# A change to a kernel

A Trainium2 kernel in Tile for eight cores. Each change is traced through the code before it is run; then its result is given, and at the end why.

## The inputs

From the reference program:

~~~python
kernel_name = 'mk_early_fusion_d1_tok_img1024_r4_20f143'
~~~

The reference program's inputs, by name, type and shape, before any split over the cores:

~~~text
x: bfloat16 [16, 256, 64, 2]
txt: bfloat16 [16, 128, 256]
L0_tok_log_dt: bfloat16 [256]
L0_tok_inv_A_real: bfloat16 [256, 64]
L0_tok_A_imag: bfloat16 [256, 64]
L0_tok_B_ri: bfloat16 [256, 64, 2]
L0_attn_rby: bfloat16 [3]
L0_attn_Wq: bfloat16 [256, 256]
L0_attn_bq: bfloat16 [256]
L0_attn_Wk: bfloat16 [256, 256]
L0_attn_bk: bfloat16 [256]
L0_attn_Wv: bfloat16 [256, 256]
L0_attn_bv: bfloat16 [256]
L0_attn_Wo: bfloat16 [256, 256]
L0_attn_bo: bfloat16 [256]
L0_attn_ln_gamma: bfloat16 [256]
L0_attn_ln_beta: bfloat16 [256]
L0_ffn_shared_up: bfloat16 [2, 128, 256]
L0_ffn_shared_down: bfloat16 [2, 256, 128]
L0_ffn_routed_up: bfloat16 [16, 128, 256]
L0_ffn_routed_down: bfloat16 [16, 256, 128]
L0_ffn_router_w: bfloat16 [16, 256]
~~~

## The kernel

This version passes the check below. Parts that the changes do not touch are left out, as marked.

~~~python
import math
import numpy as np
import concourse.bass as bass
import concourse.tile as tile
from concourse import mybir
from concourse.masks import make_identity
F32 = mybir.dt.float32
BF = mybir.dt.bfloat16
ACT = mybir.ActivationFunctionType
ALU = mybir.AluOpType
AX = mybir.AxisListType
ALL = ("core_a", "core_b", "hbm")
GROUPS = [list(range(8))]
S = 384
# ... lines 15 to 23 left out
def _pos_table():
# ... lines 25 to 31 left out
    t = pos[:, :, None] / den[None, None, :] / (2 * math.pi)
    return np.repeat(t, 2, axis=2).astype(np.float32)
MROW = np.zeros((128, 4), np.float32)
AMASK = np.where(np.arange(128) % 32 >= 16, 0x7FFF, 0xFFFF).astype(np.uint16).reshape(128, 1)
# ... lines 36 to 38 left out
def kernel(tc, ins, outs):
    nc = tc.nc
    out = outs[0]
    with (
        tc.sbuf_pool(name="const", bufs=1) as cp,
        tc.psum_pool(name="ps", bufs=2) as pp,
    ):
        with tc.sbuf_pool(name="early", bufs=1) as ep:
            st = _early(tc, nc, ins, cp, ep, pp)
        with tc.sbuf_pool(name="work", bufs=2, reuse_waits="tile") as wp:
            _late(tc, nc, out, cp, wp, pp, st)
def _early(tc, nc, ins, cp, ep, pp):
    V, A, G, T = nc.vector, nc.scalar, nc.gpsimd, nc.tensor
    def ps2(dtype=F32):
        if dtype == F32:
            return pp.tile([128, 2, 512], F32, tag="s", name="pss")
        return pp.tile([128, 2, 1024], BF, tag="s", name="psz")
    def psc():
        return pp.tile([128, 512], F32, tag="c", name="psc")
    def ps(dtype=F32):
        if dtype == F32:
            return pp.tile([128, 512], F32, tag="a", name="psa")
        return pp.tile([128, 1024], BF, tag="a", name="psb")
    idb = cp.tile([128, 128], BF, name="idb")
    make_identity(nc, idb[:])
    prm = ep.tile([16, 2, 128], BF, name="prm")
    nc.sync.dma_start(out=prm[:, 0, :], in_=ins["L0_tok_inv_A_real"][:, :].rearrange("(g h) n -> g (h n)", h=2))
    ldt = ep.tile([16, 2], BF, name="ldt")
    nc.sync.dma_start(out=ldt[:], in_=ins["L0_tok_log_dt"][:].rearrange("(g h) -> g h", h=2))
    nc.sync.dma_start(out=prm[:, 1, :], in_=ins["L0_tok_A_imag"][:, :].rearrange("(g h) n -> g (h n)", h=2))
    bri = ep.tile([16, 128, 2], BF, name="bri")
    nc.sync.dma_start(out=bri[:], in_=ins["L0_tok_B_ri"][:, :, :].rearrange("(g h) n r -> g (h n) r", h=2))
    ctn = ep.tile([128, 4, 128], BF, name="ctn")
    nc.sync.dma_start(out=ctn[:], in_=ins["x"][:, :, :, :].rearrange("c (m f) n r -> (c m) f (n r)", f=4))
    wrm = cp.tile([1, 2], F32, name="wrm")
    V.memset(wrm[:], 0.0)
    A.activation(wrm[:], wrm[:], ACT.Exp)
    wn = {}
    for nm in ("Wq", "Wk", "Wv", "Wo"):
        w = ep.tile([128, 2, 256], BF, name="n" + nm)
        nc.sync.dma_start(out=w[:], in_=ins["L0_attn_" + nm][:, :].rearrange("(o p) i -> p o i", p=128))
        wn[nm] = w
    bqn = ep.tile([8, 32], BF, name="bqn")
    nc.sync.dma_start(out=bqn[:], in_=ins["L0_attn_bq"][:].rearrange("(o d) -> o d", o=8))
    ams = cp.tile([128, 1], mybir.dt.uint16, name="ams")
    amsd = nc.inline_tensor(AMASK, name="amsd")
    nc.sync.dma_start(out=ams[:], in_=amsd[:, :])
    msk = cp.tile([128, 4], F32, name="msk")
    mskd = nc.inline_tensor(MROW, name="mskd")
    nc.sync.dma_start(out=msk[:], in_=mskd[:, :])
    rby = cp.tile([128, 3], BF, name="rby")
    nc.sync.dma_start(out=rby[:], in_=ins["L0_attn_rby"][:].partition_broadcast(128))
    t0 = ep.tile([128, 3, 256], F32, name="t0")
    post = nc.inline_tensor(_pos_table(), name="postab")
    nc.sync.dma_start(out=t0[:], in_=post[:, :, :])
    txt = cp.tile([128, 2, 256], BF, name="txt")
    nc.sync.dma_start(out=txt[:], in_=ins["txt"][:, :, :].rearrange("b p d -> p b d"))
    bc = {}
    for nm in ("bv", "bo", "ln_gamma", "ln_beta"):
        w = cp.tile([128, 256], BF, name="c" + nm)
        nc.sync.dma_start(out=w[:], in_=ins["L0_attn_" + nm][:].partition_broadcast(128))
        bc[nm] = w
    rwn = ep.tile([16, 256], BF, name="rwn")
    nc.sync.dma_start(out=rwn[:], in_=ins["L0_ffn_router_w"][:, :])
    upn = cp.tile([128, 18, 256], BF, name="upn")
    dnn = cp.tile([128, 18, 2, 128], BF, name="dnn")
    nc.sync.dma_start(out=upn[:, 0:2, :], in_=ins["L0_ffn_shared_up"][:, :, :].rearrange("r e h -> e r h"))
    nc.sync.dma_start(out=dnn[:, 0:2, :, :], in_=ins["L0_ffn_shared_down"][:, :, :].rearrange("r (u p) e -> p r u e", p=128))
    ruv = ins["L0_ffn_routed_up"][:, :, :].rearrange("r e h -> e r h")
    rdv = ins["L0_ffn_routed_down"][:, :, :].rearrange("r (u p) e -> p r u e", p=128)
    for q in range(4):
        nc.sync.dma_start(out=upn[:, 2 + 4 * q : 6 + 4 * q, :], in_=ruv[:, 4 * q : 4 * q + 4, :])
        nc.sync.dma_start(out=dnn[:, 2 + 4 * q : 6 + 4 * q, :, :], in_=rdv[:, 4 * q : 4 * q + 4, :, :])
    ldb = ep.tile([16, 2, 64], BF, name="ldb")
    G.tensor_copy(ldb[:], ldt[:].unsqueeze(2).to_broadcast([16, 2, 64]))
    pkp = ps2(BF)
    pin = [prm[:, 0, :], ldb[:].rearrange("g h n -> g (h n)"), prm[:, 1, :], bri[:, :, 0], bri[:, :, 1]]
    for i, ap in enumerate(pin):
        T.transpose(pkp[:, 0, 16 * i : 16 * i + 16], ap, idb[0:16, 0:16])
    pv = pkp[:, 0, 0:80].rearrange("p (a g) -> p a g", g=16)
    ex = ep.tile([128, 2, 16], F32, name="ex")
    A.activation(ex[:], pv[:, 0:2, :], ACT.Exp)
    B2 = ep.tile([128, 2, 16], F32, name="B2")
    A.mul(B2[:], pv[:, 3:5, :], 2.0)
    P = ep.tile([128, 2, 17, 16], F32, name="P")
    U = ep.tile([128, 2, 16], F32, name="U")
    sq = ep.tile([128, 2, 16], F32, name="sq")
    V.scalar_tensor_tensor(U[:, 0, :], ex[:, 0, :], -0.5, ex[:, 1, :], ALU.mult, ALU.mult)
    V.scalar_tensor_tensor(U[:, 1, :], pv[:, 2, :], 0.5, ex[:, 1, :], ALU.mult, ALU.mult)
    V.tensor_mul(sq[:], U[:], U[:])
    V.tensor_add(sq[:, 0, :], sq[:, 0, :], sq[:, 1, :])
    V.scalar_tensor_tensor(sq[:, 1, :], U[:, 0, :], -2.0, sq[:, 0, :], ALU.mult, ALU.add)
    V.tensor_scalar(sq[:, 1, :], sq[:, 1, :], 1.0, None, ALU.add)
    V.tensor_scalar(sq[:, 0, :], sq[:, 0, :], -1.0, 1.0, ALU.mult, ALU.add)
    V.reciprocal(sq[:, 1, :], sq[:, 1, :])
    V.tensor_mul(P[:, 0, 1, :], sq[:, 0, :], sq[:, 1, :])
    V.scalar_tensor_tensor(P[:, 1, 1, :], U[:, 1, :], 2.0, sq[:, 1, :], ALU.mult, ALU.mult)
    ctp = ps2(BF)
    cv = ctp[:].rearrange("p a f -> p (a f)")[:, 0:512].rearrange("p (r u f) -> p r u f", r=2, u=2)
    for r in range(2):
        for u in range(2):
            for h in range(2):
                T.transpose(cv[64 * h : 64 * h + 64, r, u, :], ctn[:, u * 2 + h, r::2], idb[:])
    ct = ep.tile([128, 16, 2, 16], BF, name="ct")
    for r in range(2):
        A.mul(
            ct[:, :, r, :].rearrange("p (m u) c -> p u m c", u=2),
            cv[:, r].rearrange("p u (c m) -> p u m c", c=16),
            1.0 - 2.0 * r,
        )
    Yb = ep.tile([128, 16, 2, 2, 4, 16], BF, name="Yb")
    G1 = ep.tile([128, 4, 16], F32, name="G1")
    G2 = ep.tile([128, 4, 2, 16], F32, name="G2")
    def products(eng, a, t):
        if t == 0:
            in1 = G1[:, a, :].unsqueeze(2).unsqueeze(3).to_broadcast([128, 16, 2, 16])
        else:
            in1 = G2[:, a].rearrange("p r g -> p g r").unsqueeze(3).to_broadcast([128, 16, 2, 16])
        return eng.tensor_mul(Yb[:, :, t, :, a, :], ct[:], in1)
    G.tensor_copy(G1[:, 0, :], B2[:, 0, :])
    G.tensor_copy(G2[:, 0, 1, :], B2[:, 1, :])
    G.tensor_scalar(G2[:, 0, 0, :], B2[:, 1, :], -1.0, None, ALU.mult)
    products(G, 0, 0)
    products(G, 0, 1)
    Pb = ep.tile([128, 2, 64, 16], BF, name="Pb")
    V.memset(Pb[:, 0, 0:1, :], 1.0)
# ... lines 165 to 171 stand in the diff
        zi = P[:, 1:2, n : n + 1, :].to_broadcast([128, 2, n, 16])
        V.tensor_mul(m1[:, :, 0:n, :], src, zr)
        V.tensor_mul(m2[:, :, 0:n, :], src, zi)
# ... lines 175 to 180 stand in the diff
    def zsq(o, z):
        q = zt[:, 0, 0]
        V.tensor_mul(q, z, z)
        V.scalar_tensor_tensor(o[:, 1, :], z[:, 0, :], 2.0, z[:, 1, :], ALU.mult, ALU.mult)
        V.tensor_sub(o[:, 0, :], q[:, 0, :], q[:, 1, :])
    def zmul(o, z, w, n):
        a, b_ = zt[:, 0, 0:n], zt[:, 1, 0:n]
        V.tensor_mul(a, z, w[:, 0:1, :].unsqueeze(1).to_broadcast([128, n, 2, 16]))
        V.tensor_mul(b_, z, w[:, 1:2, :].unsqueeze(1).to_broadcast([128, n, 2, 16]))
        V.tensor_sub(o[0], a[:, :, 0, :], b_[:, :, 1, :])
        V.tensor_add(o[1], a[:, :, 1, :], b_[:, :, 0, :])
    zsq(ZZ[:, 0], P[:, :, 16, :])
    zsq(ZZ[:, 1], ZZ[:, 0])
    zsq(ZZ[:, 2], ZZ[:, 1])
    zmul((ZZ[:, 3:4, 0, :], ZZ[:, 3:4, 1, :]), ZZ[:, 1:2], ZZ[:, 2], 1)
    zmul((G1[:, 1:4, :], G2[:, 1:4, 1, :]), ZZ[:, 1:4], B2[:], 3)
# ... lines 197 to 202 stand in the diff
    V.tensor_mul(b2[:], Pb[:, :, 1:32, :], z32[:, 1:2, :].unsqueeze(2).to_broadcast([128, 2, 31, 16]))
# ... lines 204 to 231 stand in the diff
        for c2 in range(2):
            for h in range(2):
                tot += cc.remote_dma_broadcast_einops(
                    hk[:, c2, h, :],
                    Ks[64 * h + c2 : 64 * h + 64 : 2].rearrange("p g b -> p (g b)"),
                    remote_sem=cc.sems[0],
                    rearrange="R (a S) (g b) -> S (R g) (a b)",
                    sizes={"a": 4, "g": 16, "b": 64},
# ... lines 240 to 263 stand in the diff
    gam = cp.tile([128, 256], F32, name="gam")
    G.tensor_scalar(gam[:], bc["ln_gamma"][:], scl[:, 3:4], None, ALU.mult)
    wT = {}
    for nm in ("Wk", "Wq"):
        w = cp.tile([128, 2, 16, 32], BF, name="t" + nm)
        if nm == "Wk":
            V.memset(w[:], 0.0)
        p = ps(BF)
        for o in range(2):
            for i in range(2):
                T.transpose(p[:, i * 256 + o * 128 : i * 256 + o * 128 + 128], wn[nm][:, o, i * 128 : i * 128 + 128], idb[:])
        for i in range(2):
            pv = p[:, i * 256 : i * 256 + 256].rearrange("p (h d) -> p h d", d=16)
            A.copy(w[:, i, :, 0:16], pv)
            if nm == "Wq":
                A.copy(w[:, i, :, 16:32], pv)
        wT[nm] = w
    for nm in ("Wv", "Wo"):
        w = cp.tile([128, 2, 256], BF, name="t" + nm)
        p = ps(BF)
        for o in range(2):
            for i in range(2):
                T.transpose(p[:, i * 256 + o * 128 : i * 256 + o * 128 + 128], wn[nm][:, o, i * 128 : i * 128 + 128], idb[:])
        A.copy(w[:].rearrange("p i o -> p (i o)"), p[:, 0:512])
        wT[nm] = w
    bq2 = ep.tile([8, 2, 2, 16], BF, name="bq2")
    G.tensor_copy(bq2[:], bqn[:].rearrange("o (h d) -> o h d", h=2).unsqueeze(2).to_broadcast([8, 2, 2, 16]))
    bcol = cp.tile([128, 4], F32, name="bcol")
    p = ps(BF)
    for u in range(2):
        T.transpose(p[64 * u : 64 * u + 64, 0:8], bq2[:].rearrange("o h r d -> o (h r d)"), idb[0:8, 0:8])
    for u in range(2):
        V.tensor_copy(bcol[64 * u : 64 * u + 64, :], p[64 * u : 64 * u + 64, u:8:2])
    onesb = cp.tile([128, 128], BF, name="onesb")
    V.memset(onesb[:], 1.0)
    hpw = cp.tile([128, 4], F32, name="hpw")
    G.memset(hpw[:, 0:3], -0.5)
    G.memset(hpw[:, 3:4], 0.5)
    wsq = ep.tile([128, 512], F32, name="wsq")
    wac = ep.tile([128, 1], F32, name="wac")
    wab = ep.tile([128, 1], BF, name="wab")
    cc1 = cp.tile([128, 1], F32, name="cc1")
    A.activation(wsq[:], wn["Wk"][:].rearrange("p o i -> p (o i)"), ACT.Square, accum_out=wac[:])
    V.tensor_scalar(wab[:], wac[:], 1.0 / 256.0, None, ALU.mult)
    p = ps()
    T.matmul(p[:, 0:1], lhsT=onesb[:], rhs=wab[:], start=True, stop=True)
    V.tensor_copy(cc1[:], p[:, 0:1])
    G.tensor_tensor(cc1[:], cc1[:], hpw[:, 3:4], ALU.pow)
    G.tensor_tensor(cc1[:], cc1[:], msk[:, 1:2], ALU.mult)
    rw = cp.tile([128, 2, 16], BF, name="rw")
    p = ps(BF)
    for i in range(2):
        T.transpose(p[:, 16 * i : 16 * i + 16], rwn[:, 128 * i : 128 * i + 128], idb[0:16, 0:16])
    V.tensor_copy(rw[:].rearrange("p i e -> p (i e)"), p[:, 0:32])
    sel = cp.tile([128, 16, 128], BF, name="sel")
    G.tensor_copy(sel[:], idb[:, 0:16].unsqueeze(2).to_broadcast([128, 16, 128]))
    return dict(
        txt=txt, hk=hk, pe=pe, pebo=pebo, bc=bc, scl=scl, gam=gam, wT=wT, bcol=bcol, cc1=cc1, rw=rw, upn=upn, dnn=dnn,
        idb=idb, onesb=onesb, hpw=hpw, msk=msk, ams=ams, sel=sel, ps=ps, ps2=ps2, psc=psc,
    )
def _late(tc, nc, out, cp, wp, pp, st_):
    V, A, G, T = nc.vector, nc.scalar, nc.gpsimd, nc.tensor
    txt, hk, pe, pebo, bc, scl, gam, wT, bcol, cc1, rw, upn, dnn, idb, onesb, hpw, msk, ams, sel, ps, ps2, psc = (
# ... lines 327 to 376 stand in the diff
                T.matmul(
                    kbp[:, g : g + 1],
                    lhsT=wT["Wk"][:, i, 4 * g : 4 * g + 4, :].rearrange("p h d -> p (h d)"),
                    rhs=xmb[:, i : i + 1],
                    start=(g == 0 and i == 0),
                    stop=(i == 1),
                    skip_group_check=True,
# ... lines 384 to 406 stand in the diff
                T.matmul(
# ... lines 408 to 414 stand in the diff
                ALU.mult,
# ... lines 416 to 423 stand in the diff
                sp = ps2()
                for d in range(2):
                    h = hp * 2 + d
# ... lines 427 to 434 stand in the diff
                V.reduce_max(mx[:, t, 2 * hp : 2 * hp + 2], sp[:, :, 0:S], axis=AX.X)
        ng = wp.tile([128, 3, 16], BF, name="ng", bufs=1)
        V.tensor_copy(ng[:], mx[:])
        np_ = ps(BF)
        for t in range(3):
            T.transpose(np_[0:16, t * 128 : t * 128 + 128], ng[:, t, :], idb[:])
# ... lines 441 to 650 stand in the diff
~~~

## The check

Each version is built for the chip and then run in the instruction-level simulator with its race detector on. The run must end, and the outputs must be finite and agree with the reference within bounds. A version can fail by a data race, a semaphore race, a deadlock, NaN or inf, wrong values, a read of memory that it has not written, or a refusal by the build. The simulator fills memory that was never written with NaN and refuses most reads of bytes that still belong to an earlier tile. Tile gives a tile its slot at its first write; tiles of one tag take their slots in the order in which the code first writes them, while other ready work may be reordered; a deadlock over slots is found when the kernel is built. The race detector takes semaphore waits and drains, with what follows from them, as order. Queue order serves between TensorE's matmuls and transposes, except in the row-tile case below; on another engine it does not order a compute instruction's write after an earlier compute instruction's read, whatever the distance. It also counts as data races, when nothing orders them, two engines on one PSUM bank and 32-partition quadrant, reads included; two matmuls from different row tiles of one tiling mode into one bank and quadrant; and two Pool instructions in which different Q7 cores both read or both write the same 16 partitions, the cores being counted from each operand's start partition. A wait on an engine's compute instruction covers its earlier compute instructions. Most reads of SBUF or PSUM bytes last written under another tensor's name are refused, padding included.

## Change 1, to the kernel above

~~~diff
--- before.py
+++ after.py
@@ -165,7 +165,7 @@
     V.memset(Pb[:, 1, 0:1, :], 0.0)
     m1 = ep.tile([128, 2, 16, 16], F32, name="m1")
     m2 = ep.tile([128, 2, 16, 16], F32, name="m2")
-    for k in range(5):
+    def level(k):
         n = 1 << k
         src = P[:, :, 1 : n + 1, :]
         zr = P[:, 0:1, n : n + 1, :].to_broadcast([128, 2, n, 16])
@@ -175,6 +175,8 @@
         dst = (P if n < 16 else Pb)[:, :, n + 1 : 2 * n + 1, :]
         V.tensor_sub(dst[:, 0], m1[:, 0, 0:n, :], m2[:, 1, 0:n, :])
         V.tensor_add(dst[:, 1], m1[:, 1, 0:n, :], m2[:, 0, 0:n, :])
+    for k in range(4):
+        level(k)
     A.copy(Pb[:, :, 1:17, :], P[:, :, 1:17, :])
     ZZ = ep.tile([128, 4, 2, 16], F32, name="ZZ")
     zt = ep.tile([128, 2, 3, 2, 16], F32, name="zt")
@@ -197,6 +199,7 @@
     V.tensor_scalar(G2[:, 1:4, 0, :], G2[:, 1:4, 1, :], -1.0, None, ALU.mult)
     z32 = ep.tile([128, 2, 16], BF, name="z32")
     V.tensor_copy(z32[:], ZZ[:, 0])
+    level(4)
     b1 = ep.tile([128, 2, 31, 16], BF, name="b1")
     b2 = ep.tile([128, 2, 31, 16], BF, name="b2")
     V.tensor_mul(b1[:], Pb[:, :, 1:32, :], z32[:, 0:1, :].unsqueeze(2).to_broadcast([128, 2, 31, 16]))
@@ -204,28 +207,33 @@
     V.tensor_sub(Pb[:, 0, 33:64], b1[:, 0], b2[:, 1])
     V.tensor_add(Pb[:, 1, 33:64], b1[:, 1], b2[:, 0])
     products(G, 1, 0)
-    products(V, 1, 1)
     products(V, 2, 0)
-    products(G, 2, 1)
     products(V, 3, 0)
+    products(G, 1, 1)
+    products(V, 2, 1)
     last = products(V, 3, 1)
     Ks = ep.tile([128, 16, 64], BF, name="Ks")
     kps = [ps2(), ps2()]
-    kvs = [k[:].rearrange("p a (g b) -> p (a g) b", b=64) for k in kps]
-    for u in range(2):
-        for g in range(8 * u, 8 * u + 8):
-            for q, (t, r, w) in enumerate(((0, 0, 0), (1, 1, 0), (0, 1, 1), (1, 0, 1))):
-                for h in range(2):
-                    r0 = 64 * h
-                    T.matmul(
-                        kvs[h][r0 : r0 + 64, g, :],
-                        lhsT=Yb[r0 : r0 + 64, g, t, r].rearrange("p a c -> p (a c)"),
-                        rhs=Pb[r0 : r0 + 64, w, :, g],
-                        start=(q == 0),
-                        stop=(q == 3),
-                    )
-        A.copy(Ks[0:64, 8 * u : 8 * u + 8], kvs[0][0:64, 8 * u : 8 * u + 8])
-        V.tensor_copy(Ks[64:128, 8 * u : 8 * u + 8], kvs[1][64:128, 8 * u : 8 * u + 8])
+    for t in range(2):
+        for u in range(2):
+            kv = kps[u][:].rearrange("p a (g b) -> p a g b", b=64)
+            for g in range(8):
+                for q, (t_, r, w) in enumerate(((0, 0, 0), (0, 1, 1), (1, 1, 0), (1, 0, 1))):
+                    if t_ != t:
+                        continue
+                    for h in range(2):
+                        r0 = 64 * h
+                        T.matmul(
+                            kv[r0 : r0 + 64, h, g, :],
+                            lhsT=Yb[r0 : r0 + 64, 8 * u + g, t, r].rearrange("p a c -> p (a c)"),
+                            rhs=Pb[r0 : r0 + 64, w, :, 8 * u + g],
+                            start=(q == 0 and g == 0),
+                            stop=(q == 3),
+                            skip_group_check=True,
+                        )
+            if t == 1:
+                A.copy(Ks[0:64, 8 * u : 8 * u + 8], kv[0:64, 0])
+                V.tensor_copy(Ks[64:128, 8 * u : 8 * u + 8], kv[64:128, 1])
     hk = cp.tile([128, 2, 2, 256], BF, name="hk")
     with tc.collective(replica_groups=GROUPS, shared_outs=[hk[:]], sems=1) as cc:
         tot = 0
@@ -240,24 +248,26 @@
                 ) or 16
         cc.wait_inc(cc.sems[0], tot, acquire=[hk[:]])
     scl = cp.tile([128, 8], F32, name="scl")
-    with tc.issue_after(last.ins):
-        V.tensor_scalar(scl[:, 0:1], rby[:, 2:3], 0.1 * math.sin(2.0 * math.pi * 0.25), 1.0, ALU.mult, ALU.add)
-        V.reciprocal(scl[:, 0:1], scl[:, 0:1])
-        V.tensor_scalar(scl[:, 1:2], rby[:, 0:1], 0.1, 1.0, ALU.mult, ALU.add)
-        V.scalar_tensor_tensor(scl[:, 2:3], rby[:, 1:2], 0.05, scl[:, 1:2], ALU.mult, ALU.add)
-        V.scalar_tensor_tensor(scl[:, 2:3], rby[:, 2:3], 0.15, scl[:, 2:3], ALU.mult, ALU.add)
-        V.tensor_scalar(scl[:, 2:3], scl[:, 2:3], 0.25, None, ALU.mult)
-        V.scalar_tensor_tensor(scl[:, 3:4], rby[:, 2:3], 0.05, scl[:, 1:2], ALU.mult, ALU.add)
-        V.tensor_scalar(scl[:, 4:5], rby[:, 1:2], 1e-6, 1e-5, ALU.mult, ALU.add)
-        V.tensor_scalar(scl[:, 5:6], rby[:, 2:3], 0.1 * math.sin(2.0 * math.pi * 0.5), 1.0, ALU.mult, ALU.add)
-        V.memset(scl[:, 6:7], 1e-5)
-        pe = cp.tile([128, 3, 256], F32, name="pe")
-        pebo = cp.tile([128, 3, 256], F32, name="pebo")
-        V.tensor_scalar(t0[:], t0[:], scl[:, 0:1], None, ALU.mult)
-        V.tensor_scalar(t0[:, :, 1::2], t0[:, :, 1::2], 0.25, None, ALU.add)
-        BIG = 12582912.0
-        V.tensor_scalar(pe[:], t0[:], BIG, BIG, ALU.add, ALU.subtract)
-        V.tensor_sub(t0[:], t0[:], pe[:])
+    G.tensor_scalar(scl[:, 0:1], rby[:, 2:3], 0.1 * math.sin(2.0 * math.pi * 0.25), 1.0, ALU.mult, ALU.add)
+    V.reciprocal(scl[:, 0:1], scl[:, 0:1])
+    G.tensor_scalar(scl[:, 1:2], rby[:, 0:1], 0.1, 1.0, ALU.mult, ALU.add)
+    G.tensor_scalar(scl[:, 7:8], rby[:, 1:2], 0.05, None, ALU.mult)
+    G.tensor_add(scl[:, 2:3], scl[:, 7:8], scl[:, 1:2])
+    G.tensor_scalar(scl[:, 7:8], rby[:, 2:3], 0.15, None, ALU.mult)
+    G.tensor_add(scl[:, 2:3], scl[:, 7:8], scl[:, 2:3])
+    G.tensor_scalar(scl[:, 2:3], scl[:, 2:3], 0.25, None, ALU.mult)
+    G.tensor_scalar(scl[:, 7:8], rby[:, 2:3], 0.05, None, ALU.mult)
+    G.tensor_add(scl[:, 3:4], scl[:, 7:8], scl[:, 1:2])
+    G.tensor_scalar(scl[:, 4:5], rby[:, 1:2], 1e-6, 1e-5, ALU.mult, ALU.add)
+    G.tensor_scalar(scl[:, 5:6], rby[:, 2:3], 0.1 * math.sin(2.0 * math.pi * 0.5), 1.0, ALU.mult, ALU.add)
+    G.memset(scl[:, 6:7], 1e-5)
+    pe = cp.tile([128, 3, 256], F32, name="pe")
+    pebo = cp.tile([128, 3, 256], F32, name="pebo")
+    G.tensor_scalar(t0[:], t0[:], scl[:, 0:1], None, ALU.mult)
+    G.tensor_scalar(t0[:, :, 1::2], t0[:, :, 1::2], 0.25, None, ALU.add)
+    BIG = 12582912.0
+    G.tensor_scalar(pe[:], t0[:], BIG, BIG, ALU.add, ALU.subtract)
+    G.tensor_sub(t0[:], t0[:], pe[:])
     A.activation(pe[:], t0[:], ACT.Sin, scale=6.283185)
     A.activation(wrm[:], wrm[:], ACT.Exp)
     G.tensor_add(pebo[:], pe[:], bc["bo"][:].unsqueeze(1).to_broadcast([128, 3, 256]))
@@ -327,50 +337,68 @@
         st_[k]
         for k in "txt hk pe pebo bc scl gam wT bcol cc1 rw upn dnn idb onesb hpw msk ams sel ps ps2 psc".split()
     )
-    QT = cp.tile([128, 4, 2 * S], BF, name="QT")
-    KT = cp.tile([128, 4, 2 * S], BF, name="KT")
-    Vp = cp.tile([128, 2, 3, 16, 17], BF, name="Vp")
-    V.memset(Vp[:, :, :, :, 16:17], 1.0)
-    xr = cp.tile([128, 2, 3, 256], F32, name="xr")
-    hb = cp.tile([128, 2, 3, 256], F32, name="hb")
-    h2 = cp.tile([128, 2, 3, 256], F32, name="h2")
+    QT = [cp.tile([128, 4, S], BF, name="QT%d" % b) for b in range(2)]
+    KT = [cp.tile([128, 4, S], BF, name="KT%d" % b) for b in range(2)]
+    Vp = [cp.tile([128, 3, 16, 17], BF, name="Vp%d" % b) for b in range(2)]
+    xr = [cp.tile([128, 3, 256], F32, name="xr%d" % b) for b in range(2)]
+    hb = [cp.tile([128, 3, 256], F32, name="hb%d" % b) for b in range(2)]
+    h2 = [cp.tile([128, 3, 256], F32, name="h2%d" % b) for b in range(2)]
+    xb1 = [cp.tile([128, 3, 256], BF, name="xb1%d" % b) for b in range(2)]
+    xT2 = [cp.tile([128, 2, S], BF, name="xT2%d" % b) for b in range(2)]
+    osb = [cp.tile([128, 3, 256], BF, name="osb%d" % b) for b in range(2)]
+    gB = [cp.tile([128, 16, S], BF, name="gB%d" % b) for b in range(2)]
+    gd = [nc.dram_tensor("gd%d" % b, [16, S], BF) for b in range(2)]
+    sums = cp.tile([128, 2, 3, 16], F32, name="sums")
     upT = cp.tile([128, 18, 2, 128], BF, name="upT")
     dnT = cp.tile([128, 18, 256], BF, name="dnT")
-    xb1 = cp.tile([128, 2, 3, 256], BF, name="xb1")
-    xT2 = cp.tile([128, 2, 2, S], BF, name="xT2")
-    gT = cp.tile([128, 2, S], BF, name="gT")
-    gp = cp.tile([128, 2, 3, 128], BF, name="gp")
-    V.memset(gp[:], 0.0)
-    osb = cp.tile([128, 2, 3, 256], BF, name="osb")
-    sums = cp.tile([128, 2, 2, 3, 8], F32, name="sums")
+    for b in range(2):
+        V.memset(Vp[b][:, :, :, 16:17], 1.0)
     def stats(src, eps, nm):
         st = wp.tile([128, 6], F32, name="st" + nm, bufs=4)
         mv = wp.tile([128, 2], F32, name="mv" + nm, bufs=4)
         rs = wp.tile([128, 1], F32, name="rs" + nm, bufs=4)
         V.bn_stats(st[:], src)
         V.bn_aggr(mv[:], st[:])
-        V.tensor_scalar(rs[:], mv[:, 1:2], eps, None, ALU.add)
-        G.tensor_tensor(rs[:], rs[:], hpw[:, 0:1], ALU.pow)
-        return mv, rs
+        G.tensor_scalar(rs[:], mv[:, 1:2], eps, None, ALU.add)
+        pw = G.tensor_tensor(rs[:], rs[:], hpw[:, 0:1], ALU.pow)
+        return mv, rs, pw
+    xss = {}
     def ln1(b, t):
         src = txt[:, b, :] if t == 2 else hk[:, b, t, :]
-        mv, rs = stats(src, 1e-5, "a")
-        xs = wp.tile([128, 256], F32, name="xs", bufs=4)
+        mv, rs, pw = stats(src, 1e-5, "a")
+        xs = wp.tile([128, 256], F32, name="xs", bufs=6)
         V.tensor_scalar(xs[:], src, mv[:, 0:1], rs[:], ALU.subtract, ALU.mult)
-        V.tensor_add(xb1[:, b, t, :], xs[:], pe[:, t, :])
-        G.tensor_add(xr[:, b, t, :], xs[:], pebo[:, t, :])
-        G.tensor_add(hb[:, b, t, :], src, bc["ln_beta"][:])
+        V.tensor_add(xb1[b][:, t, :], xs[:], pe[:, t, :])
+        xss[b, t] = (xs, src)
+        return pw
+    def ln1_rest(b, t):
+        xs, src = xss[b, t]
+        G.tensor_add(xr[b][:, t, :], xs[:], pebo[:, t, :])
+        G.tensor_add(hb[b][:, t, :], src, bc["ln_beta"][:])
     def qkv(b):
-        cs = slice(b * S, b * S + S)
         xT = wp.tile([128, 2, S], BF, name="xT")
-        xm = wp.tile([128, 2], F32, name="xm")
         xmb = wp.tile([128, 2], BF, name="xmb")
+        xp = [ps(BF), ps(BF)]
+        for t in (2, 0, 1):
+            for i in range(2):
+                T.transpose(xp[i][:, t * 128 : t * 128 + 128], xb1[b][:, t, i * 128 : i * 128 + 128], idb[:])
+        if b == 0:
+            A.copy(xT[:, 0, :], xp[0][:, 0:S])
+        else:
+            V.tensor_copy(xT[:, 0, :], xp[0][:, 0:S])
+        V.tensor_copy(xT[:, 1, :], xp[1][:, 0:S])
+        xmp = ps()
         for i in range(2):
-            xp = ps(BF)
-            for t in (2, 0, 1):
-                T.transpose(xp[:, t * 128 : t * 128 + 128], xb1[:, b, t, i * 128 : i * 128 + 128], idb[:])
-            A.activation(xT[:, i, :], xp[:, 0:S], ACT.Copy, accum_out=xm[:, i : i + 1])
-        V.tensor_scalar(xmb[:], xm[:], -1.0 / S, None, ALU.mult)
+            for k, t in enumerate((2, 0, 1)):
+                T.matmul(
+                    xmp[:, i : i + 1],
+                    lhsT=xb1[b][:, t, i * 128 : i * 128 + 128],
+                    rhs=onesb[:, 0:1],
+                    start=(i == 0 and k == 0),
+                    stop=(k == 2),
+                    skip_group_check=True,
+                )
+        V.tensor_scalar(xmb[:], xmp[:, 0:2], -1.0 / S, None, ALU.mult)
         kbp = ps()
         for g in range(4):
             for i in range(2):
@@ -384,23 +412,30 @@
                 )
         kb = wp.tile([128, 4], F32, name="kb")
         V.tensor_scalar(kb[:], kbp[:, 0:4], cc1[:], None, ALU.add)
+        def proj(nm, g, p):
+            for i in range(2):
+                T.matmul(
+                    p,
+                    lhsT=wT[nm][:, i, 4 * g : 4 * g + 4, :].rearrange("p h d -> p (h d)"),
+                    rhs=xT[:, i, :],
+                    start=(i == 0),
+                    stop=(i == 1),
+                )
         for g in range(4):
-            for nm in ("Wk", "Wq"):
-                p = ps()
-                for i in range(2):
-                    T.matmul(
-                        p[:, 0:S],
-                        lhsT=wT[nm][:, i, 4 * g : 4 * g + 4, :].rearrange("p h d -> p (h d)"),
-                        rhs=xT[:, i, :],
-                        start=(i == 0),
-                        stop=(i == 1),
-                    )
-                if nm == "Wk":
-                    V.tensor_scalar(KT[:, g, cs], p[:, 0:S], kb[:, g : g + 1], scl[:, 2:3], ALU.add, ALU.mult)
-                else:
-                    A.activation(QT[:, g, cs], p[:, 0:S], ACT.Identity, bias=bcol[:, g : g + 1])
-                    qu = QT[:, g, cs].bitcast(mybir.dt.uint16)
-                    V.tensor_scalar(qu, qu, ams[:], None, ALU.bitwise_and)
+            if b == 0:
+                pq = ps2()
+                pk_, pq_ = pq[:, 0, 0:S], pq[:, 1, 0:S]
+            else:
+                pk_, pq_ = ps()[:, 0:S], ps()[:, 0:S]
+            proj("Wq", g, pq_)
+            proj("Wk", g, pk_)
+            if b == 0:
+                A.activation(QT[b][:, g, :], pq_, ACT.Identity, bias=bcol[:, g : g + 1])
+            else:
+                V.tensor_scalar(QT[b][:, g, :], pq_, bcol[:, g : g + 1], None, ALU.add)
+            qu = QT[b][:, g, :].bitcast(mybir.dt.uint16)
+            V.tensor_scalar(qu, qu, ams[:], None, ALU.bitwise_and)
+            V.tensor_scalar(KT[b][:, g, :], pk_, kb[:, g : g + 1], scl[:, 2:3], ALU.add, ALU.mult)
         for t in range(3):
             p = ps()
             for i in range(2):
@@ -408,7 +443,7 @@
                     p[:, 0:256], lhsT=xT[:, i, t * 128 : t * 128 + 128], rhs=wT["Wv"][:, i, :], start=(i == 0), stop=(i == 1)
                 )
             V.scalar_tensor_tensor(
-                Vp[:, b, t, :, 0:16],
+                Vp[b][:, t, :, 0:16],
                 p[:, 0:256].rearrange("p (h d) -> p h d", d=16),
                 scl[:, 5:6],
                 bc["bv"][:].rearrange("p (h d) -> p h d", d=16),
@@ -416,8 +451,7 @@
                 ALU.add,
             )
     def true_max(b):
-        cs = slice(b * S, b * S + S)
-        V.tensor_scalar(KT[:, :, cs], KT[:, :, cs], msk[:, 2:3], msk[:, 3:4], ALU.mult, ALU.add)
+        V.tensor_scalar(KT[b][:], KT[b][:], msk[:, 2:3], msk[:, 3:4], ALU.mult, ALU.add)
         mx = wp.tile([128, 3, 16], F32, name="mx", bufs=1)
         for t in range(3):
             for hp in range(8):
@@ -427,8 +461,8 @@
                     g, j = h // 4, h % 4
                     T.matmul(
                         sp[:, d, 0:S],
-                        lhsT=QT[32 * j : 32 * j + 16, g, b * S + t * 128 : b * S + t * 128 + 128],
-                        rhs=KT[32 * j : 32 * j + 16, g, cs],
+                        lhsT=QT[b][32 * j : 32 * j + 16, g, t * 128 : t * 128 + 128],
+                        rhs=KT[b][32 * j : 32 * j + 16, g, :],
                         start=True,
                         stop=True,
                     )
@@ -441,210 +475,239 @@
         ngT = wp.tile([16, S], BF, name="ngT", bufs=1)
         V.tensor_copy(ngT[:], np_[0:16, 0:S])
         for g in range(4):
-            nc.sync.dma_start(out=QT[16:128:32, g, cs], in_=ngT[4 * g : 4 * g + 4, :])
-    def attn(b, exact=False):
-        cs = slice(b * S, b * S + S)
+            nc.sync.dma_start(out=QT[b][16:128:32, g, :], in_=ngT[4 * g : 4 * g + 4, :])
+    def attn(b, exact=False, hooks=()):
         nr = 17 if exact else 32
         if exact:
             true_max(b)
-        OT = wp.tile([128, 2, S], BF, name="OT")
         acc = {}
-        def logits(g, t):
-            E = wp.tile([128, 4, S], BF, name="E", bufs=4)
-            for jp in range(2):
-                sp = ps2()
-                for d in range(2):
-                    j = jp * 2 + d
-                    T.matmul(
-                        sp[:, d, 0:S],
-                        lhsT=KT[32 * j : 32 * j + nr, g, b * S + t * 128 : b * S + t * 128 + 128],
-                        rhs=QT[32 * j : 32 * j + nr, g, cs],
-                        start=True,
-                        stop=True,
-                    )
-                A.activation(E[:, 2 * jp : 2 * jp + 2, :], sp[:, :, 0:S], ACT.Exp)
+        def logits(q, t, hp):
+            E = wp.tile([128, 2, 4, 128], BF, name="E", bufs=6)
+            sp = ps2()
+            for k in range(8):
+                g, j = 2 * hp + k // 4, k % 4
+                d, c = j % 2, 2 * (k // 4) + j // 2
+                T.matmul(
+                    sp[:, d, c * 128 : c * 128 + 128],
+                    lhsT=KT[b][32 * j : 32 * j + nr, g, t * 128 : t * 128 + 128],
+                    rhs=QT[b][32 * j : 32 * j + nr, g, q * 128 : q * 128 + 128],
+                    start=True,
+                    stop=True,
+                    skip_group_check=True,
+                )
+            A.activation(E[:].rearrange("p d c k -> p d (c k)"), sp[:], ACT.Exp)
             return E
-        def values(g, t, E):
-            u = g // 2
-            if g % 2 == 0 and t == 0:
-                acc[u] = psc()
-            av = acc[u][:, 0:408].rearrange("p (q h d) -> p q h d", q=3, h=8)
-            for j in range(4):
-                h = 4 * g + j
-                for q in range(3):
-                    T.matmul(
-                        av[:, q, h % 8, :],
-                        lhsT=E[:, j, q * 128 : q * 128 + 128],
-                        rhs=Vp[:, b, t, h, :],
-                        start=(g % 2 == 0 and t == 0 and j == 0 and q == 0),
-                        stop=(t == 2),
-                        skip_group_check=True,
-                    )
-            if g % 2 == 1 and t == 2:
-                V.tensor_copy(sums[:, b, u], av[:, :, :, 16])
-                rc = wp.tile([128, 3, 8], F32, name="rc")
-                V.reciprocal(rc[:], sums[:, b, u])
-                O = wp.tile([128, 3, 8, 16], BF, name="O")
-                V.tensor_mul(O[:], av[:, :, :, 0:16], rc[:].unsqueeze(3).to_broadcast([128, 3, 8, 16]))
+        def values(q, t, hp, E):
+            if t == 0 and hp == 0:
+                acc[q] = psc()
+            av = acc[q][:, 0:272].rearrange("p (h d) -> p h d", d=17)
+            for k in range(8):
+                j = k % 4
+                d, c = j % 2, 2 * (k // 4) + j // 2
+                h = 8 * hp + k
+                T.matmul(
+                    av[:, h, :],
+                    lhsT=E[:, d, c, :],
+                    rhs=Vp[b][:, t, h, :],
+                    start=(t == 0 and hp == 0 and k == 0),
+                    stop=(t == 2),
+                    skip_group_check=True,
+                )
+            if t == 2 and hp == 1:
+                V.tensor_copy(sums[:, b, q, :], av[:, :, 16])
+                rc = wp.tile([128, 16], F32, name="rc")
+                V.reciprocal(rc[:], sums[:, b, q, :])
+                O = wp.tile([128, 16, 16], BF, name="O")
+                V.tensor_mul(O[:], av[:, :, 0:16], rc[:].unsqueeze(2).to_broadcast([128, 16, 16]))
                 op = ps(BF)
-                for q in range(3):
-                    T.transpose(op[:, q * 128 : q * 128 + 128], O[:, q].rearrange("p h d -> p (h d)"), idb[:])
-                V.tensor_copy(OT[:, u, :], op[:, 0:S])
+                for u in range(2):
+                    T.transpose(op[:, u * 128 : u * 128 + 128], O[:, 8 * u : 8 * u + 8, :].rearrange("p h d -> p (h d)"), idb[:])
+                OT = wp.tile([128, 2, 128], BF, name="OT")
+                V.tensor_copy(OT[:].rearrange("p u q -> p (u q)"), op[:, 0:256])
+                post(b, q, OT)
         prev = None
-        for g in range(4):
+        for q in range(3):
             for t in range(3):
-                E = logits(g, t)
-                if prev is not None:
-                    values(*prev)
-                prev = (g, t, E)
+                for hp in range(2):
+                    E = logits(q, t, hp)
+                    if prev is not None:
+                        values(*prev)
+                        if prev[1] == 2 and prev[2] == 1 and len(hooks) > prev[0]:
+                            hooks[prev[0]]()
+                    prev = (q, t, hp, E)
         values(*prev)
-        return OT
-    def flag(b):
-        ok = wp.tile([128, 48], F32, name="ok")
-        cnt = wp.tile([128, 1], F32, name="cnt")
-        cntb = wp.tile([128, 1], BF, name="cntb")
-        fl = wp.tile([1, 1], mybir.dt.int32, name="fl")
-        sm = sums[:, b].rearrange("p u q h -> p (u q h)")
-        V.tensor_scalar(ok[:], sm, 1e-25, None, ALU.is_ge)
-        V.scalar_tensor_tensor(ok[:], sm, 1e32, ok[:], ALU.is_le, ALU.mult)
-        V.reduce_sum(cnt[:], ok[:], axis=AX.X)
-        V.tensor_copy(cntb[:], cnt[:])
+        if len(hooks) > 2:
+            hooks[2]()
+    def post(b, t, OT):
         p = ps()
-        T.matmul(p[0:1, 0:1], lhsT=onesb[:, 0:1], rhs=cntb[:], start=True, stop=True)
-        V.tensor_scalar(fl[:], p[0:1, 0:1], 128.0 * 48.0 - 0.5, None, ALU.is_lt)
-        return fl
-    def post(b, OT):
-        rp = psr = None
-        lg = wp.tile([128, 3, 20], F32, name="lg")
-        V.memset(lg[:, :, 16:20], -3e38)
-        xc = wp.tile([128, 3, 256], BF, name="xc")
-        for t in range(3):
-            p = ps()
-            y = wp.tile([128, 256], F32, name="y", bufs=3)
-            for i in range(2):
-                T.matmul(
-                    p[:, 0:256], lhsT=OT[:, i, t * 128 : t * 128 + 128], rhs=wT["Wo"][:, i, :], start=(i == 0), stop=(i == 1)
-                )
-            V.tensor_add(y[:], p[:, 0:256], xr[:, b, t, :])
-            mv, rs = stats(y[:], scl[:, 4:5], "b")
-            V.scalar_tensor_tensor(y[:], y[:], mv[:, 0:1], gam[:], ALU.subtract, ALU.mult)
-            V.scalar_tensor_tensor(h2[:, b, t, :], y[:], rs[:], hb[:, b, t, :], ALU.mult, ALU.add)
-            mv, rs = stats(h2[:, b, t, :], 1e-5, "c")
-            V.tensor_scalar(xc[:, t, :], h2[:, b, t, :], mv[:, 0:1], rs[:], ALU.subtract, ALU.mult)
+        y = wp.tile([128, 256], F32, name="y", bufs=3)
         for i in range(2):
-            xp = ps(BF)
-            for t in range(3):
-                T.transpose(xp[:, t * 128 : t * 128 + 128], xc[:, t, i * 128 : i * 128 + 128], idb[:])
-            V.tensor_copy(xT2[:, b, i, :], xp[:, 0:S])
+            T.matmul(p[:, 0:256], lhsT=OT[:, i, :], rhs=wT["Wo"][:, i, :], start=(i == 0), stop=(i == 1))
+        V.tensor_add(y[:], p[:, 0:256], xr[b][:, t, :])
+        mv, rs, _ = stats(y[:], scl[:, 4:5], "b")
+        V.scalar_tensor_tensor(y[:], y[:], mv[:, 0:1], gam[:], ALU.subtract, ALU.mult)
+        V.scalar_tensor_tensor(h2[b][:, t, :], y[:], rs[:], hb[b][:, t, :], ALU.mult, ALU.add)
+        mv, rs, _ = stats(h2[b][:, t, :], 1e-5, "c")
+        xc = wp.tile([128, 256], BF, name="xc")
+        V.tensor_scalar(xc[:], h2[b][:, t, :], mv[:, 0:1], rs[:], ALU.subtract, ALU.mult)
+        xp = ps(BF)
+        for i in range(2):
+            T.transpose(xp[:, i * 128 : i * 128 + 128], xc[:, i * 128 : i * 128 + 128], idb[:])
+        V.tensor_copy(xT2[b][:, :, t * 128 : t * 128 + 128], xp[:, 0:256].rearrange("p (i q) -> p i q", i=2))
+    def router(b, t0, t1):
+        n = t1 - t0
+        c0, c1 = t0 * 128, t1 * 128
         rp = ps()
-        for t in range(3):
+        for t in range(n):
             for i in range(2):
                 T.matmul(
                     rp[:, 16 * t : 16 * t + 16],
-                    lhsT=xT2[:, b, i, t * 128 : t * 128 + 128],
+                    lhsT=xT2[b][:, i, c0 + t * 128 : c0 + t * 128 + 128],
                     rhs=rw[:, i, :],
                     start=(t == 0 and i == 0),
                     stop=(i == 1),
                     skip_group_check=True,
                 )
-        V.tensor_copy(lg[:, :, 0:16], rp[:, 0:48].rearrange("p (t e) -> p t e", e=16))
+        lg = wp.tile([128, 3, 20], F32, name="lg")
+        V.memset(lg[:, :, 16:20], -3e38)
+        V.tensor_copy(lg[:, 0:n, 0:16], rp[:, 0 : 16 * n].rearrange("p (t e) -> p t e", e=16))
         m8 = wp.tile([128, 3, 8], F32, name="m8")
         rep = wp.tile([128, 3, 20], F32, name="rep")
         ex = wp.tile([128, 3, 16], F32, name="ex")
         dn = wp.tile([128, 3, 16], F32, name="dn")
         rm = wp.tile([128, 3], F32, name="rm")
-        for t in range(3):
+        gp = wp.tile([128, 3, 16], BF, name="gp")
+        for t in range(n):
             V.max(m8[:, t, :], lg[:, t, 0:16])
-        V.tensor_sub(ex[:], lg[:, :, 0:16], m8[:, :, 0:1].to_broadcast([128, 3, 16]))
-        A.activation(ex[:], ex[:], ACT.Tanh, scale=0.5)
-        V.memset(m8[:, :, 4:8], -3e38)
-        for t in range(3):
+        exn, dnn_ = ex[:, 0:n, :], dn[:, 0:n, :]
+        V.tensor_sub(exn, lg[:, 0:n, 0:16], m8[:, 0:n, 0:1].to_broadcast([128, n, 16]))
+        A.activation(exn, exn, ACT.Tanh, scale=0.5)
+        V.memset(m8[:, 0:n, 4:8], -3e38)
+        for t in range(n):
             V.match_replace(rep[:, t, :], m8[:, t, :], lg[:, t, :], 3e38)
-        V.tensor_tensor(rep[:, :, 0:16], rep[:, :, 0:16], lg[:, :, 0:16], ALU.not_equal)
-        V.tensor_scalar(dn[:], ex[:], -1.0, 1.0, ALU.mult, ALU.add)
-        V.reciprocal(dn[:], dn[:])
-        V.scalar_tensor_tensor(ex[:], ex[:], 1.0, dn[:], ALU.add, ALU.mult)
-        V.reduce_sum(rm[:], ex[:], axis=AX.X)
-        V.tensor_mul(ex[:], ex[:], rep[:, :, 0:16])
-        V.reciprocal(rm[:], rm[:])
-        V.tensor_mul(gp[:, b, :, 0:16], ex[:], rm[:].unsqueeze(2).to_broadcast([128, 3, 16]))
+        V.tensor_tensor(rep[:, 0:n, 0:16], rep[:, 0:n, 0:16], lg[:, 0:n, 0:16], ALU.not_equal)
+        V.tensor_scalar(dnn_, exn, -1.0, 1.0, ALU.mult, ALU.add)
+        V.reciprocal(dnn_, dnn_)
+        V.scalar_tensor_tensor(exn, exn, 1.0, dnn_, ALU.add, ALU.mult)
+        V.reduce_sum(rm[:, 0:n], exn, axis=AX.X)
+        V.tensor_mul(exn, exn, rep[:, 0:n, 0:16])
+        V.reciprocal(rm[:, 0:n], rm[:, 0:n])
+        V.tensor_mul(gp[:, 0:n, :], exn, rm[:, 0:n].unsqueeze(2).to_broadcast([128, n, 16]))
         gtp = ps(BF)
-        for t in range(3):
-            T.transpose(gtp[:, t * 128 : t * 128 + 128], gp[:, b, t, :], idb[:])
-        V.tensor_copy(gT[:, b, :], gtp[:, 0:S])
-    def moe(b):
-        fo = [psc(), psc()]
-        for ep in range(9):
+        for t in range(n):
+            T.transpose(gtp[0:16, t * 128 : t * 128 + 128], gp[:, t, :], idb[:])
+        gT = wp.tile([16, S], BF, name="gT")
+        V.tensor_copy(gT[:, c0:c1], gtp[0:16, 0 : n * 128])
+        nc.sync.dma_start(out=gd[b][:, c0:c1], in_=gT[:, c0:c1])
+        nc.sync.dma_start(out=gB[b][:, :, c0:c1], in_=gd[b][:, c0:c1].partition_broadcast(128))
+    def moe(b, t0, t1):
+        n = (t1 - t0) * 128
+        c0, c1 = t0 * 128, t1 * 128
+        per = {384: 2, 256: 4, 128: 8}[n]
+        fo = [psc() for _ in range((t1 - t0 + 1) // 2)]
+        for e in range(0, 18, per):
+            k = min(per, 18 - e)
             u = ps2()
-            for d in range(2):
-                for i in range(2):
-                    T.matmul(
-                        u[:, d, 0:S], lhsT=upT[:, 2 * ep + d, i, :], rhs=xT2[:, b, i, :], start=(i == 0), stop=(i == 1)
-                    )
-            ac = wp.tile([128, 2, S], BF, name="ac", bufs=4)
-            A.activation(ac[:], u[:, :, 0:S], ACT.Gelu)
-            if ep > 0:
+            for i in range(k):
+                if per == 2:
+                    o = u[:, i, 0:S]
+                else:
+                    o = u[:].rearrange("p a f -> p (a f)")[:, i * n : i * n + n]
                 for d in range(2):
-                    gb = ps()
-                    T.matmul(gb[:, 0:S], lhsT=sel[:, 2 * ep + d - 2, :], rhs=gT[:, b, :], start=True, stop=True)
-                    V.tensor_mul(ac[:, d, :], ac[:, d, :], gb[:, 0:S])
-            for d in range(2):
-                for t in range(3):
+                    T.matmul(o, lhsT=upT[:, e + i, d, :], rhs=xT2[b][:, d, c0:c1], start=(d == 0), stop=(d == 1), skip_group_check=True)
+            ac = wp.tile([128, 1024], BF, name="ac", bufs=4)
+            av = ac[:, 0 : k * n].rearrange("p (k c) -> p k c", c=n)
+            if per == 2:
+                A.activation(av, u[:, :, 0:S], ACT.Gelu)
+            else:
+                A.activation(ac[:, 0 : k * n], u[:].rearrange("p a f -> p (a f)")[:, 0 : k * n], ACT.Gelu)
+            i0 = max(0, 2 - e)
+            if i0 < k:
+                V.tensor_mul(av[:, i0:k], av[:, i0:k], gB[b][:, e + i0 - 2 : e + k - 2, c0:c1])
+            for i in range(k):
+                for t in range(t1 - t0):
                     T.matmul(
                         fo[t // 2][:, (t % 2) * 256 : (t % 2) * 256 + 256],
-                        lhsT=ac[:, d, t * 128 : t * 128 + 128],
-                        rhs=dnT[:, 2 * ep + d, :],
-                        start=(ep == 0 and d == 0 and t != 1),
-                        stop=(ep == 8 and d == 1),
+                        lhsT=av[:, i, t * 128 : t * 128 + 128],
+                        rhs=dnT[:, e + i, :],
+                        start=(e == 0 and i == 0 and t % 2 == 0),
+                        stop=(e + i == 17),
                         skip_group_check=True,
                     )
-        for t in range(3):
-            V.tensor_add(osb[:, b, t, :], fo[t // 2][:, (t % 2) * 256 : (t % 2) * 256 + 256], h2[:, b, t, :])
+        for t in range(t1 - t0):
+            V.tensor_add(osb[b][:, t0 + t, :], fo[t // 2][:, (t % 2) * 256 : (t % 2) * 256 + 256], h2[b][:, t0 + t, :])
     def expert_weights():
-        for e0 in range(0, 18, 4):
-            ne = min(4, 18 - e0)
+        k = 0
+        for e0 in range(0, 18, 2):
             for src, dst in ((upn, upT), (dnn, dnT)):
                 p = ps(BF)
-                for e in range(ne):
+                for e in range(2):
                     for i in range(2):
                         sv = src[:, e0 + e, i * 128 : i * 128 + 128] if src is upn else src[:, e0 + e, i, :]
                         T.transpose(p[:, (e * 2 + i) * 128 : (e * 2 + i + 1) * 128], sv, idb[:])
-                dv = dst[:, e0 : e0 + ne].rearrange("p e i f -> p (e i f)") if src is upn else dst[:, e0 : e0 + ne].rearrange("p e f -> p (e f)")
-                V.tensor_copy(dv, p[:, 0 : ne * 256])
+                dv = dst[:, e0 : e0 + 2]
+                dv = dv.rearrange("p e i f -> p (e i f)") if src is upn else dv.rearrange("p e f -> p (e f)")
+                A.copy(dv, p[:, 0:512])
     def send(b):
         ev = wp.tile([128, 8, 768], BF, name="ev")
         with tc.collective(replica_groups=GROUPS, shared_outs=[ev[:]], sems=1) as cc:
             cc.remote_dma_broadcast_einops(
-                ev[:], osb[:, b].rearrange("p t f -> p (t f)"), remote_sem=cc.sems[0], repeat="R p f -> S p R f"
+                ev[:], osb[b][:].rearrange("p t f -> p (t f)"), remote_sem=cc.sems[0], repeat="R p f -> S p R f"
             )
             cc.wait_inc(cc.sems[0], 16, acquire=[ev[:]])
-        ov = out[:, :, :].rearrange("(R c) s d -> R c s d", c=2)
-        for R in range(8):
-            nc.sync.dma_start(out=ov[R, b, 0:256, :].rearrange("(p t) d -> p (t d)", t=2), in_=ev[:, R, 0:512])
-            nc.sync.dma_start(out=ov[R, b, 256:384, :], in_=ev[:, R, 512:768])
-    def guard(b, fl):
-        rv = nc.values_load(fl[0:1, 0:1], min_val=0, max_val=1)
-        with tc.If(rv > 0):
-            post(b, attn(b, exact=True))
-            moe(b)
-    for b in range(2):
-        ln1(b, 2)
-    for t in range(2):
-        ln1(0, t)
+        ov = out[:, :, :].rearrange("(R c) s d -> c s R d", c=2)
+        for t in range(2):
+            nc.sync.dma_start(out=ov[b, t:256:2], in_=ev[:, :, t * 256 : t * 256 + 256])
+        nc.sync.dma_start(out=ov[b, 256:384], in_=ev[:, :, 512:768])
+    def flags():
+        ok = wp.tile([128, 96], F32, name="ok")
+        cnt = wp.tile([128, 1], F32, name="cnt")
+        cntb = wp.tile([128, 2], BF, name="cntb")
+        call = cp.tile([128, 8, 2], BF, name="call")
+        fl = cp.tile([1, 1], mybir.dt.int32, name="fl")
+        fs = cp.tile([1, 1], F32, name="fs")
+        sm = sums[:].rearrange("p b q h -> p (b q h)")
+        V.memset(cntb[:], 0.0)
+        V.tensor_scalar(ok[:], sm, 1e-25, None, ALU.is_ge)
+        V.scalar_tensor_tensor(ok[:], sm, 1e32, ok[:], ALU.is_le, ALU.mult)
+        V.reduce_sum(cnt[:], ok[:], axis=AX.X)
+        V.tensor_copy(cntb[:, 0:1], cnt[:])
+        with tc.collective(replica_groups=GROUPS, shared_outs=[call[:]], sems=1) as cc:
+            cc.remote_dma_broadcast_einops(call[:], cntb[:], remote_sem=cc.sems[0], repeat="R p f -> S p R f")
+            cc.wait_inc(cc.sems[0], 16, acquire=[call[:]])
+        p = ps()
+        T.matmul(p[0:1, 0:16], lhsT=onesb[:, 0:1], rhs=call[:].rearrange("p r f -> p (r f)"), start=True, stop=True)
+        V.reduce_sum(fs[:], p[0:1, 0:16], axis=AX.X)
+        V.tensor_scalar(fl[:], fs[:], 8.0 * 128.0 * 96.0 - 0.5, None, ALU.is_lt)
+        return fl
+    pws = [ln1(b, 2) for b in range(2)]
+    with tc.issue_after(pws[1].ins):
+        for b in range(2):
+            ln1_rest(b, 2)
+    expert_weights()
+    pws = [ln1(0, t) for t in range(2)]
+    with tc.issue_after(pws[1].ins):
+        for t in range(2):
+            ln1_rest(0, t)
     qkv(0)
-    for t in range(2):
-        ln1(1, t)
-    O0 = attn(0)
-    qkv(1)
-    expert_weights()
-    f0 = flag(0)
-    post(0, O0)
-    O1 = attn(1)
-    f1 = flag(1)
-    post(1, O1)
-    moe(0)
-    guard(0, f0)
+    def mid():
+        pws = [ln1(1, t) for t in range(2)]
+        with tc.issue_after(pws[1].ins):
+            for t in range(2):
+                ln1_rest(1, t)
+        qkv(1)
+    attn(0, hooks=(mid, lambda: None, lambda: router(0, 0, 3)))
+    attn(1, hooks=(lambda: None, lambda: router(1, 0, 2), lambda: router(1, 2, 3)))
+    fl = flags()
+    moe(0, 0, 3)
     send(0)
-    moe(1)
-    guard(1, f1)
+    moe(1, 0, 2)
+    moe(1, 2, 3)
     send(1)
+    rv = nc.values_load(fl[0:1, 0:1], min_val=0, max_val=1)
+    with tc.If(rv > 0):
+        for b in range(2):
+            attn(b, exact=True)
+            router(b, 0, 3)
+            moe(b, 0, 3)
+            send(b)
~~~

### Trace

1. The diff, hunk by hunk.
 - `level(k)` replaces the loop, with `level(4)` moved after `z32`; touches P, Pb, m1, m2.
 - `products` order and engines change. Ks matmuls become t, u, g, q, h; touches kps (tag "s").
 - `scl` (all but its `reciprocal`), `t0` and `pe` arithmetic moves from Vector to Pool, without `issue_after`.
 - QT, KT, Vp, xr, hb, h2, xb1, xT2 and osb split per batch. gB and the DRAM tensors gd are new; gp and gT become work tiles.
 - `stats` also returns `pw`, and `ln1` is split. `qkv` takes means by matmul and has new PSUM shapes.
 - `logits` takes (q, t, hp) and puts eight heads in one two-bank tile. `values` keeps one "c" bank per q.
 - `post`, `router`, `moe`, `expert_weights`, `send`, `flags` and the final order are rewritten. The fallback sits in one If with sends inside.

2. `level`. For k=0..3, n=1,2,4,8 fills P[2..16]. `level(4)` has n=16, reads P[1..16] and writes Pb[17..32]. Is Pb[17..31] needed before that? The first reader is `b1`, `Pb[:, :, 1:32, :]`, after `level(4)`. `zsq(ZZ[:, 0], P[:, :, 16, :])` needs only P[16], from k=3. Closed.

3. Ks accumulation. `kv[r0:r0+64, h, g, :]` puts h=0 in bank 0 on partitions 0-63 and h=1 in bank 1 on 64-127. With t=0, u=0, g=0, q=0, `start=True` clears that bank's quadrants. At g=1, q=0 there is no start: bits are clear, so it overwrites. The tuple at q=1 has t_=0 and adds. The t=1 pass brings q=2,3, which add. Does kps[1] disturb kps[0] in between? It is another two-bank tile, so no. Row tiles 0 and 64 go to different banks, and quadrants differ too. ScalarE reads bank 0, VectorE bank 1. Closed.

4. `scl` on Pool. Column 7 is scratch: written with rby1*0.05, added to column 1 into column 2, rewritten with rby2*0.15, added, then again for column 3. Each value matches the old formula. Operands are SBUF only, legal for Pool, and start at partition 0, so a core meets its own partitions. Closed.

5. `qkv` mean. `xmp[:, i]` gets three matmuls with `start` only at i=0, k=0. Column 1 finds its bit clear and overwrites, then adds. The sum over tokens times -1/S equals the old mean. Operands are bf16 into fp32 PSUM. For b=0, Wq goes to bank 1 and Wk to bank 0 of one tile, each with K=128. For b=1, two "a" tiles are used, of two slots, and both are read before the next g. Closed.

6. `logits`. The lines are `d, c = j % 2, 2 * (k // 4) + j // 2`, output `sp[:, d, c * 128 : c * 128 + 128]`, `lhsT=KT[b][32 * j : 32 * j + nr, ...]`, with nr=32. By hand for hp=0:
 - k=0: j=0, rows 0-31, bank d=0, columns 0-127.
 - k=1: j=1, rows 32-63, bank 1, columns 0-127.
 - k=2: j=2, rows 64-95, bank 0, columns 128-255.
 - k=3: j=3, rows 96-127, bank 1, columns 128-255.
 - k=4: j=0, g=1, bank 0, columns 256-383.
 - k=7: j=3, bank 1, columns 384-511.
 Each output has 128 columns of M, so it covers all four quadrants. Values: each region is written once, so the repeated `start=True` does no harm, and `h = 8 * hp + k` in `values` equals 4g+j. Head indexing is right.

7. Is anything ordering k=0 against k=2? K=32 selects a 32-row tile, and rows 0-31 and 64-95 are different row tiles of one mode. Both write bank 0, in every quadrant. The columns are disjoint, but the Trainium skill's PSUM page says different row tiles may not access one bank at the same time, that software must synchronise them, and that such writes collide at 4 or more fp32 columns. Here there are 128. Both are TensorE instructions in one tile, which get queue order only, and queue order does not serve across row tiles. Between them stands only k=1, with no wait on completion of k=0. The ACT Exp reads after k=7 and so orders nothing inside the group.
 The old `logits` took `sp = ps2()` per pair jp and gave j=0 and j=1 a bank each, so no bank met two row tiles before its read. The new tile gives each bank two: j=0 and 2 in bank 0, j=1 and 3 in bank 1. The failure stands, and recurs in every call from `attn(0)`.

8. `values`. One bank, 272 of 512 columns, K=128, start once per q. acc[q] is read at t=2, hp=1, and two "c" slots cover the overlap. The hook `mid` runs after q=0 has been drained, while E of q=1 is live; E has 6 buffers. No slot cycle appears.

9. `moe`. For n=384, per=2, one bank each. For n=256, per=4: i=0,1 share bank 0, but i=0 has both d's done before i=1 starts, with K=128. At e=16, k=2. Gates for e=0, i0=2 read gB rows 0:2. For n=128, per=8 the trips are e=0, 8, 16, the last with k=2. `fo` starts at even t only, and t=1 overwrites clear bits. Closed.

10. Space per partition. Growth is mainly gB: 2*16*384*2 = 24,576 bytes. E stays 12,288 (6*2048 against 4*3072), ac grows by 2,048 and xs by 2,048. A rough sum gives about 128 KB for const and 68 KB for work, some 196 KB against about 212,800 bytes. It fits with room.

11. `flags` and the If. cntb is memset, then column 0 is set. 16 columns sum to at most 8*128*96 = 98,304, compared with minus 0.5, so all cores take the same branch. Whether a collective inside the If builds, and how gd's write-then-read is ordered, does not show in the printed lines; the Trainium skill does not say for this builder.

12. Weighing. The row-tile conflict of step 7 follows from the printed indices: k=2 brings no wait of its own after k=0, since both only need KT and QT of the same batch and the same g and a tile that is already held. It is met in the first logits group. The open points of step 11 come later or would be build matters without evidence. The forecast is a PSUM data race between matmuls of different row tiles in one bank.

Verdict before the run: it fails with a data race (chance of passing: 5 in 100).

### Result

The version failed with a data race.

~~~text
concourse.bass_interp.WorkerRaceCondition: Worker process crashed during simulation: 1 (exit code 1), 2 (exit code 1), 3 (exit code 1), 4 (exit code 1), 5 (exit code 1), 6 (exit code 1), 7 (exit code 1), 8 (exit code 1)
Worker 1 raised bass_rust.PsumBankConflict: PSUM bank conflict (core 0): PE WRITE(pss_761) and the earlier PE WRITE(pss_761) both use PSUM bank 0, partitions 0-31, and nothing orders them: the earlier instruction is PE instruction #554 and engine PE is only synchronized with PE instructions through #540. PSUM collision: two Tensor Engine matmuls from different row tiles (stationary operands at SBUF partitions 0 and 64, tiling mode 32x128) write the same PSUM bank quadrant (partitions 0-127 and 0-127) without ordering. The PE array runs different row tiles of one tiling mode concurrently; on tr [cut]
Prior Instruction I-762 :  PE Matmult wait:S[DVE_88]>=110 out=[dt.float32@pss_761_set:[[1024, 128], [1, 128]]] in=[dt.bfloat16@QT0_504_set:[[1536, 32], [1, 128]], dt.bfloat16@KT0_506_set:[[1536, 32], [1, 128]]] start_tensor_calc=True stop_tensor_calc=True tile_size=(32, 128) tile_position=(0, 0) ldweights=False  layer=timed_kernel
Current Instruction I-764 :  PE Matmult out=[dt.float32@pss_761_set+128:[[1024, 128], [1, 128]]] in=[dt.bfloat16@QT0_504_set+98304:[[1536, 32], [1, 128]], dt.bfloat16@KT0_506_set+98304:[[1536, 32], [1, 128]]] start_tensor_calc=True stop_tensor_calc=True tile_size=(32, 128) tile_position=(64, 0) ldweights=False  layer=timed_kernel
Prior Instruction Traceback:
File "kernel.py", line 49, in kernel
_late(tc, nc, out, cp, wp, pp, st)
File "kernel.py", line 699, in _late
attn(0, hooks=(mid, lambda: None, lambda: router(0, 0, 3)))
File "kernel.py", line 532, in attn
E = logits(q, t, hp)
~~~

## Trying a fix

Step 7 found this fault: I-762 and I-764 are its k=0 and k=2, row tiles (0, 0) and (64, 0), both in bank 0 of pss_761; PE is synchronized only through #540, before #554. Each bank needs one row tile, with head order matched in values.

~~~diff
--- before.py
+++ after.py
@@ -486,6 +486,6 @@
             sp = ps2()
             for k in range(8):
-                g, j = 2 * hp + k // 4, k % 4
-                d, c = j % 2, 2 * (k // 4) + j // 2
+                d, c = k % 2, k // 2
+                g, j = c, 2 * hp + d
                 T.matmul(
                     sp[:, d, c * 128 : c * 128 + 128],
@@ -503,7 +503,6 @@
             av = acc[q][:, 0:272].rearrange("p (h d) -> p h d", d=17)
             for k in range(8):
-                j = k % 4
-                d, c = j % 2, 2 * (k // 4) + j // 2
-                h = 8 * hp + k
+                d, c = k % 2, k // 2
+                h = 4 * c + 2 * hp + d
                 T.matmul(
                     av[:, h, :],
~~~

Bank d now takes only row tile j = 2 * hp + d, with four values of g in disjoint columns; the slot's next group follows its Exp. Over hp 0 and 1, h = 4 * c + 2 * hp + d names all 16 heads once, matching KT, QT and Vp. No space or count changes. The stop after the first attention group leaves the later parts unrun, chiefly the gd round trip and the final sends, so a hidden second fault is the main risk. Chance of passing: 77 in 100.

The patched version passed the check.

The run confirms the regrouping and the matching head order in `values`; the patched version was not run on a chip. The patch cures the fault without added waits. It gives up grouping four row tiles: one `logits` call now uses two. `true_max` and the Ks matmuls already keep one row tile per bank, so neither needs mending. Whether the fallback arm ran is not shown. The forecast's "The stop after the first attention group" is false: it came inside that group, at k=2.

## Why change 1 failed

The deciding rule is that different row tiles of one tiling mode must not write one PSUM bank and quadrant unordered; the check and the Trainium skill's PSUM page both state it. Before the change, a new `ps2()` per pair gave each bank one head before its read. A chip would be harmed: that page reports error 1004 for this pattern from 4 fp32 columns per matmul, and here there are 128.

The trace in hindsight. The forecast was right. Step 7 decided it, and step 12 places it in the first logits group, which the traceback through `attn(0` and the I-762 operands without offset confirm. Step 6's bank and column table, step 9's trip counts and step 10's byte figures for gB, E, ac and xs recount correctly. Step 11 left two doubts. The collective inside `tc.If` builds, since this version reached simulation. The write-then-read through `gd` lies after the stop; the patched version keeps those lines and passes. Whether its fallback arm ran is not shown.

To carry over. When matmuls with fewer than 128 contraction rows are packed into a shared PSUM tile, list for each bank and quadrant the start partition of every stationary operand; two different row tiles of one tiling mode there need a completion wait or an explicit drain between them, or separate banks or quadrants.
